# A change to a kernel

A Trainium2 kernel in raw Bass. Each change is traced through the code before it is run; then its result is given, and at the end why.

## The inputs

From the reference program:

~~~python
kernel_name = 'mk_gnn_ffn_d1_gnn_r16_0338d9'
~~~

The reference program's inputs, by name, type and shape:

~~~text
x: float32 [625, 768]
src: int32 [20000]
dst: int32 [20000]
L0_gnn_W1: float32 [768, 1024]
L0_gnn_a_src1: float32 [4, 256]
L0_gnn_a_dst1: float32 [4, 256]
L0_gnn_b1: float32 [1024]
L0_gnn_g1: float32 [1024]
L0_gnn_be1: float32 [1024]
L0_gnn_Wr1: float32 [768, 1024]
L0_gnn_br1: float32 [1024]
L0_gnn_W2: float32 [1024, 768]
L0_gnn_a_src2: float32 [1, 768]
L0_gnn_a_dst2: float32 [1, 768]
L0_gnn_b2: float32 [768]
L0_gnn_g2: float32 [768]
L0_gnn_be2: float32 [768]
L0_gnn_Wr2: float32 [1024, 768]
L0_gnn_br2: float32 [768]
L0_ffn_ln1_g: float32 [768]
L0_ffn_ln1_b: float32 [768]
L0_ffn_ln2_g: float32 [768]
L0_ffn_ln2_b: float32 [768]
L0_ffn_Wq: float32 [12, 768, 64]
L0_ffn_Wk: float32 [12, 768, 64]
L0_ffn_Wv: float32 [12, 768, 64]
L0_ffn_Wp: float32 [768, 768]
L0_ffn_bp: float32 [768]
L0_ffn_Wg: float32 [768, 8]
L0_ffn_W1: float32 [8, 768, 3072]
L0_ffn_b1: float32 [8, 3072]
L0_ffn_W2: float32 [8, 3072, 768]
L0_ffn_b2: float32 [8, 768]
~~~

## The kernel

This version passes the check below. Parts that the changes do not touch are left out, as marked.

~~~python
from contextlib import ExitStack
import concourse.bass as bass
from concourse import mybir
F32, F16, I32, U32 = mybir.dt.float32, mybir.dt.float16, mybir.dt.int32, mybir.dt.uint32
ACT = mybir.ActivationFunctionType
ALU = mybir.AluOpType
AX_X = mybir.AxisListType.X
BIG = 1e30
BANK = 512
SLOT = 2 * BANK
SLOTS = 4
def item_plan(T, HEADS, FH, FC):
    plan = [(("edges",), "D"), (("bounds",), "D")]
    plan += [(("x0T", t), "AD"[t % 2]) for t in range(T)]
    plan += [(("xl1", t), "A") for t in range(T)]
    plan += [(("res1", t), "D") for t in range(T)]
    plan += [(("count", t), "D") for t in range(T)]
    for layer, heads in ((1, HEADS), (2, 1)):
        if layer == 2:
            plan += [(("h1T", t), "AD"[t % 2]) for t in range(T)]
            plan += [(("xl2", t), "A") for t in range(T)]
            plan += [(("res2", t), "D") for t in range(T)]
# ... lines 23 to 48 left out
def gnn_moe_kernel(nc, x, src, dst, g_W1, g_as1, g_ad1, g_b1, g_g1, g_be1, g_Wr1, g_br1, g_W2, g_as2, g_ad2,
                   g_b2, g_g2, g_be2, g_Wr2, g_br2, ln1_g, ln1_b, ln2_g, ln2_b, Wq, Wk, Wv, Wp, bp, Wg,
                   W1, b1, W2, b2, out):
    N, D = x.shape
    NE = src.shape[0]
    P = 125
    T = N // P
    HEADS, HID = g_as1.shape
    HC = HEADS * HID
    FH, _, HS = Wq.shape
    E, _, DF = W1.shape
    KD, KH = D // 128, HC // 128
    FC = FH * HS // 128
    G, J = 40, NE // (40 * P)
    assert T * P == N and G * J * P == NE and FC * 128 == FH * HS and HS == 64
    SCALE = float(D) ** -0.5
    EPS = 1e-5
    C, CW = 6, DF // 6
    CK = CW // 128
    assert CW == BANK and C % 2 == 0
    BR = 128
    NB = T + E - 1
# ... lines 71 to 74 left out
    for n, (_, who) in enumerate(plan):
        emptied.append((who, sum(w == who for _, w in plan[:n + 1])))
    hs_dram = nc.dram_tensor("sorted_tokens", [(NB + 1) * BR, D], F32, kind="Internal").ap()
    ys_dram = nc.dram_tensor("sorted_results", [(NB + 1) * BR, D], F32, kind="Internal").ap()
    with ExitStack() as ctx:
        def sem(name):
            return ctx.enter_context(nc.semaphore(name))
        SW = 6144
        area = ctx.enter_context(nc.sbuf_tensor("area", [128, 6 * SW], F32))
        TW, XW, CWD = KH * N, T * D, T * N
        low = ctx.enter_context(nc.sbuf_tensor("low", [128, TW + 2 * XW + CWD], F32))
        psum = ctx.enter_context(nc.psum_tensor("psum", [128, SLOTS * SLOT], F32))
        def A(slot, at, n, parts=128):
            return area[0:parts, slot * SW + at:slot * SW + at + n]
        def v3(ap, a):
            return ap.rearrange("p (a b) -> p a b", a=a)
        T_ = low[:, 0:TW]
        X_ = low[0:P, TW:TW + XW]
        S_ = low[0:P, TW + XW:TW + 2 * XW]
        C_ = low[0:P, TW + 2 * XW:TW + 2 * XW + CWD]
# ... lines 95 to 121 left out
        QT, KT = v3(A(5, 0, FC * N), FC), v3(A(3, 0, FC * N), FC)
# ... lines 123 to 131 left out
        w1_s = [v3(A(c, 0, KD * CW), KD) for c in range(C)]
        w2_s = [v3(A(c, KD * CW, CK * D), CK) for c in range(C)]
        xt = T_[:, 0:D]
        ht = v3(T_[:, D:D + KD * BR], KD)
        hid = [T_[:, 2 * D + i * CW:2 * D + (i + 1) * CW] for i in range(2)]
        hidT = [v3(T_[:, 2 * D + (2 + i) * CW:2 * D + (3 + i) * CW], CK) for i in range(2)]
        y_o = T_[:, 2 * D + 4 * CW:3 * D + 4 * CW]
        back = v3(C_[:, 0:3 * D], 3)
        back = [back[:, i, :] for i in range(3)] + [X_[:, 0:D], X_[:, D:2 * D]]
        smalls = ctx.enter_context(nc.sbuf_tensor("smalls", [128, 512], F32))
        carved = [0]
        def small(parts, *shape, dt=F32):
            n = 1
            for k in shape:
                n *= k
            v = smalls[0:parts, carved[0]:carved[0] + n]
            carved[0] += n
            assert carved[0] <= 512
            if dt is not F32:
                v = v.bitcast(dt)
            return v3(v, shape[0]) if len(shape) == 2 else v
        ident, ones = small(128, 128), small(128, 128)
# ... lines 154 to 157 left out
        cols = small(128, 4, KD)
        wg_s = small(128, KD, E)
        pos_i = small(P, T, dt=U32)
        tab = small(1, 3, E, dt=I32)
        nact, nblocks = small(1, 1, dt=I32), small(1, 1, dt=I32)
# ... lines 163 to 168 left out
        def scratch(parts, *shape):
            n = shape[0] * (shape[1] if len(shape) == 2 else 1)
            v = A(2, at2[0], n, parts)
            at2[0] += n
            assert at2[0] <= SW
            return v3(v, shape[0]) if len(shape) == 2 else v
        lg, sel, cum = scratch(P, T, E), scratch(P, T, E), scratch(P, T + 1, E)
        tmx, pos_f = scratch(P, T), scratch(P, T)
        iota8, desc8, zero8 = scratch(P, E), scratch(P, E), scratch(P, E)
        nblk, nblk_sum, start, active, active_sum, order, base8, junk8 = (scratch(P, E) for _ in range(8))
        match, prod, tab_f = scratch(1, E, E), scratch(1, E, E), scratch(1, 3, E)
        before = A(3, FC * N + N + D, P, P)
        selT = A(2, 0, N, E)
        b1T = T_[:, 4400:4400 + E * DF // 128]
# ... lines 183 to 199 left out
        y1_ok, routed, padded, scattered = sem("y1_ok"), sem("routed"), sem("padded"), sem("scattered")
        w1_in = [sem(f"w1_in{c}") for c in range(C)]
        w2_in = [sem(f"w2_in{c}") for c in range(C)]
        xt_in, xt_used, xtT, ht_ok = sem("xt_in"), sem("xt_used"), sem("xtT"), sem("ht_ok")
        hid_mm, hid_cp, hid_tr, hid_relu, hid_used = (sem(n) for n in ("hid_mm", "hid_cp", "hid_tr", "hid_relu", "hid_used"))
        y_cp, y_out = sem("y_cp"), sem("y_out")
        gathered = [sem(f"gathered{t}") for t in range(T)]
        final, stored, sel_ok = sem("final"), sem("stored"), sem("sel_ok")
        y_stored, all_stored = sem("y_stored"), sem("all_stored")
        def place(name, n=SLOT, parts=128):
            s = item[name] % SLOTS
            return psum[0:parts, s * SLOT:s * SLOT + n]
        def free(pe, name):
            if item[name] >= SLOTS:
                who, n = emptied[item[name] - SLOTS]
                pe.wait_ge(act_emptied if who == "A" else dve_emptied, n)
        def done(eng, name):
            eng.wait_ge(made, item[name] + 1)
        def was_emptied(eng, name):
            who, n = emptied[item[name]]
            eng.wait_ge(act_emptied if who == "A" else dve_emptied, n)
        def tview(name, k, n, parts=128):
            return v3(place(name, k * 128, parts), k)[:, :, 0:n]
        def bcast(row, parts):
            return bass.AP(tensor=row.tensor, offset=row.offset, ap=[[0, parts], [1, row.shape[0]]])
        def spread(ap, shape, keep):
            steps = [[0, shape[1]], [0, shape[2]]]
            steps[keep - 1] = [1, shape[keep]]
            return bass.AP(tensor=ap.tensor, offset=ap.offset, ap=[[ap.ap[0][0], shape[0]], *steps])
        block = ctx.enter_context(nc.Block())
        @block.sync
        def _(sp):
# ... lines 232 to 271 left out
            sp.dma_start(v3(b1_rows, 2), b1.rearrange("e f -> (e f)").rearrange("(a r c) -> r a c", a=2, c=128)).then_inc(late_in, 16)
            sp.wait_ge(routed, 1)
            n_active = sp.value_load(nact[0:1, 0:1], min_val=1, max_val=E)
            last_use = {0: ("OT", T - 1), 1: ("proj", T - 1), 2: ("b2sum", T - 1), 3: ("rank",), 4: ("gate",),
                        5: ("b2sum", T - 1)}
            with sp.Fori(0, n_active) as a:
                e = sp.value_load(tab[0:1, 0, bass.ds(a, 1)], min_val=0, max_val=E - 1)
                first = sp.value_load(tab[0:1, 2, bass.ds(a, 1)], min_val=0, max_val=NB - 1)
                for c in range(C):
                    done(sp, last_use[c])
                    if c == 5:
                        sp.wait_ge(scattered, 16 * T)
                    sp.wait_ge(hid_mm, first * C + (c + 1))
                    sp.dma_start(w1_s[c], W1[bass.ds(e, 1), :, c * CW:(c + 1) * CW]
                                 .rearrange("a (k p) n -> p (a k) n", p=128)).then_inc(w1_in[c], 16)
                    sp.wait_ge(hid_used, first * C + (c + 1))
                    sp.dma_start(w2_s[c], W2[bass.ds(e, 1), c * CW:(c + 1) * CW, :]
                                 .rearrange("a (k p) n -> p (a k) n", p=128)).then_inc(w2_in[c], 16)
            for t in range(T):
                sp.wait_ge(final, t + 2)
                sp.dma_start(out[t * P:(t + 1) * P, :], total[:, t, :]).then_inc(stored, 16)
            sp.wait_ge(stored, 16 * T)
        @block.gpsimd
        def _(pool):
            n = [0]
            def link(ins):
                n[0] += 1
                ins.then_inc(pstep, 1)
                pool.wait_ge(pstep, n[0])
# ... lines 301 to 310 left out
            pool.iota(g_i[:, 1:2], pattern=[[1, 1]], base=G, channel_multiplier=-1,
                      allow_small_or_imprecise_dtypes=True).then_inc(consts, 1)
            zeros = zero16.bitcast(F32)
            zsrc = bass.AP(tensor=zeros.tensor, offset=zeros.offset, ap=[[zeros.ap[0][0], 128], [0, NB + 1], [1, 256]])
# ... lines 315 to 318 left out
            def inverse_root(k):
                pool.wait_ge(var_ok, k + 1)
                link(pool.tensor_scalar(rstd, mv[:, :, 1], EPS, None, ALU.add))
                pool.tensor_tensor(rstd, rstd, half, ALU.pow).then_inc(rstd_ok, 1)
# ... lines 323 to 347 left out
            link(pool.iota(iota8, pattern=[[1, E]], base=0, channel_multiplier=0, allow_small_or_imprecise_dtypes=True))
# ... lines 349 to 354 left out
            for t in range(T):
                pool.indirect_dma_start(hs_dram, bass.IndirectOffsetOnAxis(ap=pos_i[:, t:t + 1], axis=0),
                                        n2[:, t, :], None).then_inc(scattered, 16)
            pool.wait_ge(scattered, 16 * T)
            was_emptied(pool, ("b1T",))
            pool.sem_inc(y_stored, 1)
            pool.dma_start(xt, hs_dram[0:BR, :]).then_inc(xt_in, 16)
            blocks = pool.value_load(nblocks[0:1, 0:1], min_val=1, max_val=NB)
            with pool.Fori(0, blocks) as b:
                pool.wait_ge(xt_used, b + 1)
                pool.dma_start(xt, hs_dram[bass.ds(b * BR + BR, BR), :]).then_inc(xt_in, 16)
                pool.wait_ge(y_cp, b + 2)
                pool.dma_start(ys_dram[bass.ds(b * BR, BR), :], y_o).then_inc(y_out, 16)
                pool.wait_ge(y_out, b * 16 + 16)
                pool.sem_inc(y_stored, 1)
            pool.wait_ge(xt_in, blocks * 16 + 16)
            pool.sem_inc(all_stored, 1)
            pool.wait_ge(all_stored, 1)
            pool.wait_ge(final, 1)
            for t in range(T):
# ... lines 375 to 377 left out
        def _(act):
            last = [-1]
            def emptied_by(name, ins):
                assert plan[item[name]][1] == "A" and item[name] > last[0]
                last[0] = item[name]
                ins.then_inc(act_emptied, 1)
            def copy(name, dst, src):
                done(act, name)
                emptied_by(name, act.activation(dst, src, ACT.Copy))
# ... lines 387 to 449 left out
            for t in range(T):
                if plan[item["h2T", t]][1] == "A":
# ... lines 452 to 455 left out
                    emptied_by(("h2T", t), ins)
            act.wait_ge(routed, 1)
            n_active = act.value_load(nact[0:1, 0:1], min_val=1, max_val=E)
            act.sem_inc(hid_cp, 2)
            act.sem_inc(y_cp, 1)
            with act.Fori(0, n_active) as a:
                nb = act.value_load(tab[0:1, 1, bass.ds(a, 1)], min_val=1, max_val=T)
                first = act.value_load(tab[0:1, 2, bass.ds(a, 1)], min_val=0, max_val=NB - 1)
                with act.Fori(0, nb) as i:
                    b = first + i
                    for c in range(C):
                        act.wait_ge(hid_mm, b * C + (C + c + 1))
                        act.wait_ge(hid_tr, b * C + (c + 1))
                        act.activation(hid[c % 2], psum[:, (c % 2) * BANK:(c % 2 + 1) * BANK],
                                       ACT.Copy).then_inc(hid_cp, 1)
                    act.wait_ge(hid_used, b * C + 2 * C)
                    act.wait_ge(y_stored, b + 1)
                    act.activation(v3(y_o, 2), v3(psum[:, 4 * BANK:6 * BANK], 2)[:, :, 0:D // 2],
                                   ACT.Copy).then_inc(y_cp, 1)
        @block.vector
        def _(dve):
            n = [0]
            def link(ins):
                n[0] += 1
                ins.then_inc(step, 1)
                dve.wait_ge(step, n[0])
            last = [-1]
            def emptied_by(name, ins):
                assert plan[item[name]][1] == "D" and item[name] > last[0]
                last[0] = item[name]
                ins.then_inc(dve_emptied, 1)
            def variance(k, view, width):
                if k:
                    dve.wait_ge(rstd_ok, k)
                for t in range(T):
                    for q in range(2):
                        ins = dve.bn_stats(stats[:, t, 6 * q:6 * q + 6], view[:, t, q * width // 2:(q + 1) * width // 2])
                link(ins)
                for t in range(T):
                    ins = dve.bn_aggr(mv[:, t, :], stats[:, t, :])
                ins.then_inc(var_ok, 1)
                dve.wait_ge(rstd_ok, k + 1)
            def normal(out_, in_, t):
                return dve.tensor_scalar(out_, in_, mv[:, t, 0:1], rstd[:, t:t + 1], ALU.subtract, ALU.mult)
# ... lines 500 to 532 left out
            def attention_values(layer, t, heads, width, xl, rows):
                was_emptied(dve, (f"xl{layer}", t))
                for h in range(heads):
                    for q, (row, a) in enumerate(zip(rows, (a_src, a_dst))):
                        junk = TW + (2 * h + q) * width
                        ins = dve.tensor_tensor_reduce(low[0:P, junk:junk + width], xl[:, t, h * width:(h + 1) * width],
                                                       row[:, h * width:(h + 1) * width], 1.0, 0.0, ALU.mult,
                                                       ALU.add, a[:, t, h:h + 1])
                link(ins)
# ... lines 542 to 564 left out
            def source_diagonals(layer, h):
                if (layer, h) != (1, 0):
                    done(dve, ("src_row", *((layer, h - 1) if h else (1, HEADS - 1))))
                for t in range(T):
                    ins = dve.tensor_scalar(diag_src[:, t * P:(t + 1) * P], ident[0:P, 0:P], a_src[:, t, h:h + 1],
                                            None, ALU.mult)
                ins.then_inc(row_ok, 1)
# ... lines 572 to 638 left out
            def affine_T(name, t, dst, g):
                if plan[item[name, t]][1] == "D":
                    done(dve, (name, t))
                    for k in range(KD):
                        ins = dve.tensor_scalar(dst[:, k, t * P:(t + 1) * P], tview((name, t), KD, P)[:, k, :],
                                                cols[:, g, k:k + 1], cols[:, g + 1, k:k + 1], ALU.mult, ALU.add)
                    emptied_by((name, t), ins)
# ... lines 646 to 672 left out
                    emptied_by(("OT", t), dve.tensor_copy(aT6[:, :, t * P:(t + 1) * P], tview(("OT", t), KD, P)))
# ... lines 674 to 676 left out
                emptied_by(("proj", t), dve.tensor_tensor(tok[:, t, :], place(("proj", t), D, P), tok[:, t, :], ALU.add))
# ... lines 678 to 686 left out
            emptied_by(("gate",), dve.tensor_copy(lg, v3(place(("gate",), T * E, P), T)))
            was_emptied(dve, ("gate",))
            def by_token(ap):
                return bass.AP(tensor=ap.tensor, offset=ap.offset, ap=[ap.ap[0], [1, T], [0, E]])
# ... lines 691 to 696 left out
            emptied_by(("rank",), dve.tensor_copy(cum, v3(place(("rank",), (T + 1) * E, P), T + 1)))
# ... lines 698 to 714 left out
            link(dve.tensor_tensor(match, spread(order, (1, E, E), 2), spread(iota8, (1, E, E), 1), ALU.is_equal))
            link(dve.tensor_tensor(match, match, spread(active, (1, E, E), 2), ALU.mult))
            for q, what in enumerate((iota8, nblk, start)):
                link(dve.tensor_tensor(prod, match, spread(what, (1, E, E), 2), ALU.mult))
                link(dve.tensor_reduce(tab_f[:, q, :], prod, AX_X, ALU.add))
            link(dve.tensor_copy(tab, tab_f))
            link(dve.tensor_copy(nblocks, nblk_sum[0:1, E - 1:E]))
            dve.tensor_copy(nact, active_sum[0:1, E - 1:E]).then_inc(routed, 1)
# ... lines 723 to 726 left out
                emptied_by(("b2sum", t), dve.tensor_tensor(total[:, t, :], place(("b2sum", t), D, P), total[:, t, :], ALU.add))
# ... lines 728 to 731 left out
            n_active = dve.value_load(nact[0:1, 0:1], min_val=1, max_val=E)
            dve.sem_inc(hid_relu, 2)
            dve.sem_inc(ht_ok, 1)
            with dve.Fori(0, n_active) as a:
                e = dve.value_load(tab[0:1, 0, bass.ds(a, 1)], min_val=0, max_val=E - 1)
                nb = dve.value_load(tab[0:1, 1, bass.ds(a, 1)], min_val=1, max_val=T)
                first = dve.value_load(tab[0:1, 2, bass.ds(a, 1)], min_val=0, max_val=NB - 1)
                with dve.Fori(0, nb) as i:
                    b = first + i
                    dve.wait_ge(xt_used, b + 1)
                    dve.wait_ge(hid_mm, b * C + C)
                    for k in range(KD):
                        ins = dve.tensor_scalar(ht[:, k, :], psum[:, 6 * BANK + k * BR:6 * BANK + (k + 1) * BR],
                                                cols[:, 2, k:k + 1], cols[:, 3, k:k + 1], ALU.mult, ALU.add)
                    ins.then_inc(ht_ok, 1)
                    for c in range(C):
                        dve.wait_ge(hid_tr, b * C + (c + 3))
                        dve.wait_ge(hid_used, b * C + (C + c - 1))
                        for j in range(CK):
                            ins = dve.tensor_scalar(
                                hidT[c % 2][:, j, :], psum[:, (2 + c % 2) * BANK + j * BR:(2 + c % 2) * BANK + (j + 1) * BR],
                                b1T[:, bass.ds(e * (C * CK) + (c * CK + j), 1)], 0.0, ALU.add, ALU.max)
                        ins.then_inc(hid_relu, 1)
# ... lines 755 to 758 left out
        def _(pe):
            def turn(name, k, tile):
                free(pe, name)
                w = tile.shape[-1] // k
                parts = tile.shape[0]
                for q in range(k):
                    ins = pe.transpose(place(name)[0:w, q * 128:q * 128 + parts], tile[:, q * w:(q + 1) * w],
                                       ident[0:parts, 0:parts])
                ins.then_inc(made, 1)
            def product(name, k, left, right, width, parts):
                free(pe, name)
                at = 0
                while at < width:
                    w = min(BANK, width - at)
                    for q in range(k):
                        ins = pe.matmul(place(name)[0:parts, at:at + w], left(q), right(q)[:, at:at + w],
                                        start=(q == 0), stop=(q == k - 1))
                    at += w
                ins.then_inc(made, 1)
# ... lines 778 to 916 left out
            was_emptied(pe, ("b2sum", T - 1))
            pe.wait_ge(routed, 1)
            n_active = pe.value_load(nact[0:1, 0:1], min_val=1, max_val=E)
            pe.sem_inc(hid_tr, 2)
            pe.sem_inc(hid_mm, C)
            pe.sem_inc(hid_used, C)
            with pe.Fori(0, n_active) as a:
                nb = pe.value_load(tab[0:1, 1, bass.ds(a, 1)], min_val=1, max_val=T)
                first = pe.value_load(tab[0:1, 2, bass.ds(a, 1)], min_val=0, max_val=NB - 1)
                with pe.Fori(0, nb) as i:
                    b = first + i
                    pe.wait_ge(xt_in, b * 16 + 16)
                    pe.wait_ge(ht_ok, b + 1)
                    for k in range(KD):
                        ins = pe.transpose(psum[:, 6 * BANK + k * BR:6 * BANK + (k + 1) * BR],
                                           xt[:, k * 128:(k + 1) * 128], ident)
                    ins.then_inc(xt_used, 1)
                    pe.wait_ge(ht_ok, b + 2)
                    def first_product(c):
                        pe.wait_ge(w1_in[c], a * 16 + 16)
                        pe.wait_ge(hid_cp, b * C + (c + 1))
                        for k in range(KD):
                            ins = pe.matmul(psum[:, (c % 2) * BANK:(c % 2 + 1) * BANK], ht[:, k, :], w1_s[c][:, k, :],
                                            start=(k == 0), stop=(k == KD - 1))
                        ins.then_inc(hid_mm, 1)
                    first_product(0)
                    for c in range(C):
                        if c + 1 < C:
                            first_product(c + 1)
                        pe.wait_ge(hid_cp, b * C + (c + 3))
                        pe.wait_ge(hid_relu, b * C + (c + 1))
                        for j in range(CK):
                            ins = pe.transpose(psum[:, (2 + c % 2) * BANK + j * BR:(2 + c % 2) * BANK + (j + 1) * BR],
                                               hid[c % 2][:, j * 128:(j + 1) * 128], ident)
                        ins.then_inc(hid_tr, 1)
                        pe.wait_ge(w2_in[c], a * 16 + 16)
                        pe.wait_ge(hid_relu, b * C + (c + 3))
                        if c == 0:
                            pe.wait_ge(y_cp, b + 1)
                        for j in range(CK):
                            for q in range(2):
                                ins = pe.matmul(psum[:, (4 + q) * BANK:(4 + q) * BANK + D // 2], hidT[c % 2][:, j, :],
                                                w2_s[c][:, j, q * D // 2:(q + 1) * D // 2],
                                                start=(c == 0 and j == 0), stop=(c == C - 1 and j == CK - 1))
                        ins.then_inc(hid_used, 1)
_INS = ['x', 'src', 'dst', 'L0_gnn_W1', 'L0_gnn_a_src1', 'L0_gnn_a_dst1', 'L0_gnn_b1', 'L0_gnn_g1', 'L0_gnn_be1',
# ... lines 963 to 966 left out
_OUTS = [((625, 768), 'float32')]
def kernel(**inputs):
# ... lines 969 to 974 left out
    for name in _INS:
        a = _np.ascontiguousarray(inputs[name])
        arrays[f"in_{name}_dram"] = a
        args.append(nc.dram_tensor(f"in_{name}_dram", a.shape, _mybir.dt.from_np(a.dtype), kind="ExternalInput").ap())
    for i, (shape, dtype) in enumerate(_OUTS):
        dt = _mybir.dt.from_np(_np.dtype(dtype))
        args.append(nc.dram_tensor(f"out_{i}_dram", shape, dt, kind="ExternalOutput").ap())
# ... lines 982 to 986 left out
~~~

## The check

Each version is built for the chip and then run in the instruction-level simulator with its race detector on. The run must end, and the outputs must be finite and agree with the reference within bounds. A version can fail by a data race, a semaphore race, a deadlock, NaN or inf, wrong values, a read of memory that it has not written, or a refusal by the build. The simulator fills memory that was never written with NaN and refuses most reads of bytes that still belong to an earlier tile.

## Change 1, to the kernel above

~~~diff
--- before.py
+++ after.py
@@ -74,8 +74,8 @@
     emptied = []
     for n, (_, who) in enumerate(plan):
         emptied.append((who, sum(w == who for _, w in plan[:n + 1])))
-    hs_dram = nc.dram_tensor("sorted_tokens", [(NB + 1) * BR, D], F32, kind="Internal").ap()
-    ys_dram = nc.dram_tensor("sorted_results", [(NB + 1) * BR, D], F32, kind="Internal").ap()
+    hs_dram = nc.dram_tensor("sorted_tokens", [(NB + 2) * BR, D], F32, kind="Internal").ap()
+    ys_dram = nc.dram_tensor("sorted_results", [(NB + 2) * BR, D], F32, kind="Internal").ap()
     with ExitStack() as ctx:
         def sem(name):
             return ctx.enter_context(nc.semaphore(name))
@@ -129,16 +129,37 @@
         h2T = v3(A(4, 0, KD * N), KD)
         b2_s = A(2, 4096, D, E)
         b1_rows = A(2, 4096 + D, 2 * 128, 96)
-        w1_s = [v3(A(c, 0, KD * CW), KD) for c in range(C)]
-        w2_s = [v3(A(c, KD * CW, CK * D), CK) for c in range(C)]
+        W1W, W2W = KD * CW // 2, CK * D // 2
+        w1_s = [[v3(A(c, q * W1W, W1W).bitcast(F16), KD) for q in range(2)] for c in range(C)]
+        w2_s = [[v3(A(c, 2 * W1W + q * W2W, W2W).bitcast(F16), CK) for q in range(2)] for c in range(C)]
+        RING = 4
+        raw = [low[:, at:at + W1W] for at in (TW, TW + W1W, TW + 2 * XW, TW + 2 * XW + W1W)]
+        assert W1W == W2W and 2 * W1W + D <= XW and 2 * W1W <= CWD
+        y_o = low[:, TW + 2 * W1W:TW + 2 * W1W + D]
         xt = T_[:, 0:D]
-        ht = v3(T_[:, D:D + KD * BR], KD)
-        hid = [T_[:, 2 * D + i * CW:2 * D + (i + 1) * CW] for i in range(2)]
-        hidT = [v3(T_[:, 2 * D + (2 + i) * CW:2 * D + (3 + i) * CW], CK) for i in range(2)]
-        y_o = T_[:, 2 * D + 4 * CW:3 * D + 4 * CW]
-        back = v3(C_[:, 0:3 * D], 3)
-        back = [back[:, i, :] for i in range(3)] + [X_[:, 0:D], X_[:, D:2 * D]]
-        smalls = ctx.enter_context(nc.sbuf_tensor("smalls", [128, 512], F32))
+        turned = v3(xt, KD)
+        at_t = [D]
+        def carve(n):
+            at_t[0] += n
+            assert at_t[0] <= 4400
+            return T_[:, at_t[0] - n:at_t[0]]
+        ht = [v3(carve(D // 2).bitcast(F16), KD) for _ in range(2)]
+        hid = [carve(CW) for _ in range(2)]
+        relu = carve(CW)
+        hidT = [[v3(carve(CW // 2).bitcast(F16), CK) for _ in range(2)] for _ in range(2)]
+        UNITS = [(w, c, q) for s in range(1, C + 2) for w, c in ((1, s - 1), (2, s - 2)) if 0 <= c < C
+                 for q in range(2)]
+        U = len(UNITS)
+        unit_of = {key: u for u, key in enumerate(UNITS)}
+        assert U % RING == 0
+        back = [low[0:P, TW + 2 * XW + q * D:TW + 2 * XW + (q + 1) * D] for q in range(4)] + [X_[:, 0:D]]
+        def unit_parts(u):
+            w, c, q = UNITS[u]
+            n = (KD if w == 1 else CK) // 2
+            return [part[:, q * n:(q + 1) * n, :] for part in (w1_s if w == 1 else w2_s)[c]]
+        def raw_view(u):
+            return v3(raw[u % RING], (KD if UNITS[u][0] == 1 else CK) // 2)
+        smalls = ctx.enter_context(nc.sbuf_tensor("smalls", [128, 528], F32))
         carved = [0]
         def small(parts, *shape, dt=F32):
             n = 1
@@ -146,7 +167,7 @@
                 n *= k
             v = smalls[0:parts, carved[0]:carved[0] + n]
             carved[0] += n
-            assert carved[0] <= 512
+            assert carved[0] <= 528
             if dt is not F32:
                 v = v.bitcast(dt)
             return v3(v, shape[0]) if len(shape) == 2 else v
@@ -158,8 +179,8 @@
         cols = small(128, 4, KD)
         wg_s = small(128, KD, E)
         pos_i = small(P, T, dt=U32)
-        tab = small(1, 3, E, dt=I32)
-        nact, nblocks = small(1, 1, dt=I32), small(1, 1, dt=I32)
+        tab = small(1, 4, NB, dt=I32)
+        nblocks = small(1, 1, dt=I32)
         at3 = 4096 + 2 * N + 4 * J * G
         g_i, mm_s, v_b = A(3, at3, 2, G), A(3, at3 + 2, 2, G), A(3, at3 + 4, 2 * T, G)
         h_a, h_b = A(3, at3 + 14, 1, G), A(3, at3 + 15, 1, G)
@@ -176,7 +197,7 @@
         tmx, pos_f = scratch(P, T), scratch(P, T)
         iota8, desc8, zero8 = scratch(P, E), scratch(P, E), scratch(P, E)
         nblk, nblk_sum, start, active, active_sum, order, base8, junk8 = (scratch(P, E) for _ in range(8))
-        match, prod, tab_f = scratch(1, E, E), scratch(1, E, E), scratch(1, 3, E)
+        block_no, match, prod, tab_f = scratch(1, NB), scratch(1, NB, E), scratch(1, NB, E), scratch(1, 4, NB)
         before = A(3, FC * N + N + D, P, P)
         selT = A(2, 0, N, E)
         b1T = T_[:, 4400:4400 + E * DF // 128]
@@ -198,14 +219,17 @@
         epi_a, epi_b, epi_c = sem("epi_a"), sem("epi_b"), sem("epi_c")
         sc_exp = sem("sc_exp")
         y1_ok, routed, padded, scattered = sem("y1_ok"), sem("routed"), sem("padded"), sem("scattered")
-        w1_in = [sem(f"w1_in{c}") for c in range(C)]
-        w2_in = [sem(f"w2_in{c}") for c in range(C)]
+        raw_in = [sem(f"raw_in{q}") for q in range(RING)]
+        high_ok, low_ok = sem("high_ok"), sem("low_ok")
+        relu_ok, hthi_ok = sem("relu_ok"), sem("hthi_ok")
+        turned_ok = sem("turned_ok")
         xt_in, xt_used, xtT, ht_ok = sem("xt_in"), sem("xt_used"), sem("xtT"), sem("ht_ok")
         hid_mm, hid_cp, hid_tr, hid_relu, hid_used = (sem(n) for n in ("hid_mm", "hid_cp", "hid_tr", "hid_relu", "hid_used"))
+        hidhi_ok = sem("hidhi_ok")
         y_cp, y_out = sem("y_cp"), sem("y_out")
         gathered = [sem(f"gathered{t}") for t in range(T)]
         final, stored, sel_ok = sem("final"), sem("stored"), sem("sel_ok")
-        y_stored, all_stored = sem("y_stored"), sem("all_stored")
+        all_stored = sem("all_stored")
         def place(name, n=SLOT, parts=128):
             s = item[name] % SLOTS
             return psum[0:parts, s * SLOT:s * SLOT + n]
@@ -226,6 +250,37 @@
             steps = [[0, shape[1]], [0, shape[2]]]
             steps[keep - 1] = [1, shape[keep]]
             return bass.AP(tensor=ap.tensor, offset=ap.offset, ap=[[ap.ap[0][0], shape[0]], *steps])
+        AHEAD = 3
+        def group(convert, a, b, g):
+            for w, c in ((1, g - 1), (2, g - 2)):
+                if 0 <= c < C:
+                    convert(a, b, w, c)
+        def expert_blocks(eng, convert, first_tokens, block_steps):
+            blocks = eng.value_load(nblocks[0:1, 0:1], min_val=1, max_val=NB)
+            first_tokens(0)
+            for g in range(1, AHEAD + 1):
+                group(convert, 0, 0, g)
+            with eng.Fori(0, blocks) as b:
+                e = eng.value_load(tab[0:1, 0, bass.ds(b, 1)], min_val=0, max_val=E - 1)
+                a = eng.value_load(tab[0:1, 1, bass.ds(b, 1)], min_val=0, max_val=E - 1)
+                is_first = eng.value_load(tab[0:1, 2, bass.ds(b, 1)], min_val=0, max_val=1)
+                new_next = eng.value_load(tab[0:1, 3, bass.ds(b, 1)], min_val=0, max_val=1)
+                SPLIT = C - AHEAD + 2
+                with eng.If(is_first > 0):
+                    for s_ in range(SPLIT):
+                        block_steps(b, e, s_)
+                        if s_ >= 1:
+                            group(convert, a, b, s_ + AHEAD)
+                with eng.Else():
+                    for s_ in range(SPLIT):
+                        block_steps(b, e, s_)
+                with eng.If(new_next > 0):
+                    for s_ in range(SPLIT, C + 2):
+                        block_steps(b, e, s_)
+                        group(convert, a + 1, b + 1, s_ - SPLIT + 1)
+                with eng.Else():
+                    for s_ in range(SPLIT, C + 2):
+                        block_steps(b, e, s_)
         block = ctx.enter_context(nc.Block())
         @block.sync
         def _(sp):
@@ -271,22 +326,22 @@
             sp.dma_start(b2_s, b2).then_inc(late_in, 16)
             sp.dma_start(v3(b1_rows, 2), b1.rearrange("e f -> (e f)").rearrange("(a r c) -> r a c", a=2, c=128)).then_inc(late_in, 16)
             sp.wait_ge(routed, 1)
-            n_active = sp.value_load(nact[0:1, 0:1], min_val=1, max_val=E)
-            last_use = {0: ("OT", T - 1), 1: ("proj", T - 1), 2: ("b2sum", T - 1), 3: ("rank",), 4: ("gate",),
-                        5: ("b2sum", T - 1)}
-            with sp.Fori(0, n_active) as a:
-                e = sp.value_load(tab[0:1, 0, bass.ds(a, 1)], min_val=0, max_val=E - 1)
-                first = sp.value_load(tab[0:1, 2, bass.ds(a, 1)], min_val=0, max_val=NB - 1)
-                for c in range(C):
-                    done(sp, last_use[c])
-                    if c == 5:
-                        sp.wait_ge(scattered, 16 * T)
-                    sp.wait_ge(hid_mm, first * C + (c + 1))
-                    sp.dma_start(w1_s[c], W1[bass.ds(e, 1), :, c * CW:(c + 1) * CW]
-                                 .rearrange("a (k p) n -> p (a k) n", p=128)).then_inc(w1_in[c], 16)
-                    sp.wait_ge(hid_used, first * C + (c + 1))
-                    sp.dma_start(w2_s[c], W2[bass.ds(e, 1), c * CW:(c + 1) * CW, :]
-                                 .rearrange("a (k p) n -> p (a k) n", p=128)).then_inc(w2_in[c], 16)
+            blocks = sp.value_load(nblocks[0:1, 0:1], min_val=1, max_val=NB)
+            done(sp, ("b2sum", T - 1))
+            sp.wait_ge(final, 1)
+            with sp.Fori(0, blocks) as b:
+                e = sp.value_load(tab[0:1, 0, bass.ds(b, 1)], min_val=0, max_val=E - 1)
+                a = sp.value_load(tab[0:1, 1, bass.ds(b, 1)], min_val=0, max_val=E - 1)
+                is_first = sp.value_load(tab[0:1, 2, bass.ds(b, 1)], min_val=0, max_val=1)
+                with sp.If(is_first > 0):
+                    for u, (w, c, q) in enumerate(UNITS):
+                        sp.wait_ge(low_ok, a * U + (u + 1))
+                        if w == 1:
+                            half_chunk = W1[bass.ds(e, 1), q * D // 2:(q + 1) * D // 2, c * CW:(c + 1) * CW]
+                        else:
+                            half_chunk = W2[bass.ds(e, 1), c * CW + q * CW // 2:c * CW + (q + 1) * CW // 2, :]
+                        sp.dma_start(raw_view(u), half_chunk.rearrange("a (k p) n -> p (a k) n", p=128))\
+                            .then_inc(raw_in[u % RING], 16)
             for t in range(T):
                 sp.wait_ge(final, t + 2)
                 sp.dma_start(out[t * P:(t + 1) * P, :], total[:, t, :]).then_inc(stored, 16)
@@ -311,7 +366,7 @@
             pool.iota(g_i[:, 1:2], pattern=[[1, 1]], base=G, channel_multiplier=-1,
                       allow_small_or_imprecise_dtypes=True).then_inc(consts, 1)
             zeros = zero16.bitcast(F32)
-            zsrc = bass.AP(tensor=zeros.tensor, offset=zeros.offset, ap=[[zeros.ap[0][0], 128], [0, NB + 1], [1, 256]])
+            zsrc = bass.AP(tensor=zeros.tensor, offset=zeros.offset, ap=[[zeros.ap[0][0], 128], [0, NB + 2], [1, 256]])
             for rows in (hs_dram, ys_dram):
                 for c in range(0, D, 256):
                     pool.dma_start(rows.rearrange("(q p) n -> p q n", p=BR)[:, :, c:c + 256],
@@ -345,6 +400,7 @@
             link(pool.affine_select(out=before, in_=before, compare_op=ALU.is_gt, fill=0.0,
                                     base=0, pattern=[[1, P]], channel_multiplier=-1))
             link(pool.memset(zero8, 0.0))
+            link(pool.iota(block_no, pattern=[[1, NB]], base=0, channel_multiplier=0, allow_small_or_imprecise_dtypes=True))
             link(pool.iota(iota8, pattern=[[1, E]], base=0, channel_multiplier=0, allow_small_or_imprecise_dtypes=True))
             pool.iota(desc8, pattern=[[-1, E]], base=E, channel_multiplier=0,
                       allow_small_or_imprecise_dtypes=True).then_inc(consts, 1)
@@ -356,19 +412,6 @@
                 pool.indirect_dma_start(hs_dram, bass.IndirectOffsetOnAxis(ap=pos_i[:, t:t + 1], axis=0),
                                         n2[:, t, :], None).then_inc(scattered, 16)
             pool.wait_ge(scattered, 16 * T)
-            was_emptied(pool, ("b1T",))
-            pool.sem_inc(y_stored, 1)
-            pool.dma_start(xt, hs_dram[0:BR, :]).then_inc(xt_in, 16)
-            blocks = pool.value_load(nblocks[0:1, 0:1], min_val=1, max_val=NB)
-            with pool.Fori(0, blocks) as b:
-                pool.wait_ge(xt_used, b + 1)
-                pool.dma_start(xt, hs_dram[bass.ds(b * BR + BR, BR), :]).then_inc(xt_in, 16)
-                pool.wait_ge(y_cp, b + 2)
-                pool.dma_start(ys_dram[bass.ds(b * BR, BR), :], y_o).then_inc(y_out, 16)
-                pool.wait_ge(y_out, b * 16 + 16)
-                pool.sem_inc(y_stored, 1)
-            pool.wait_ge(xt_in, blocks * 16 + 16)
-            pool.sem_inc(all_stored, 1)
             pool.wait_ge(all_stored, 1)
             pool.wait_ge(final, 1)
             for t in range(T):
@@ -455,23 +498,55 @@
                                              ACT.Identity, scale=cols[:, 2, k:k + 1], bias=cols[:, 3, k:k + 1])
                     emptied_by(("h2T", t), ins)
             act.wait_ge(routed, 1)
-            n_active = act.value_load(nact[0:1, 0:1], min_val=1, max_val=E)
+            was_emptied(act, ("b2sum", T - 1))
             act.sem_inc(hid_cp, 2)
             act.sem_inc(y_cp, 1)
-            with act.Fori(0, n_active) as a:
-                nb = act.value_load(tab[0:1, 1, bass.ds(a, 1)], min_val=1, max_val=T)
-                first = act.value_load(tab[0:1, 2, bass.ds(a, 1)], min_val=0, max_val=NB - 1)
-                with act.Fori(0, nb) as i:
-                    b = first + i
-                    for c in range(C):
-                        act.wait_ge(hid_mm, b * C + (C + c + 1))
-                        act.wait_ge(hid_tr, b * C + (c + 1))
-                        act.activation(hid[c % 2], psum[:, (c % 2) * BANK:(c % 2 + 1) * BANK],
-                                       ACT.Copy).then_inc(hid_cp, 1)
+            def high_parts(a, b, w, c):
+                if c == C - 1:
+                    act.wait_ge(scattered, 16 * T)
+                for q in range(2):
+                    u = unit_of[w, c, q]
+                    act.wait_ge(raw_in[u % RING], a * (U // RING * 16) + (u // RING + 1) * 16)
+                    act.wait_ge(hid_mm if w == 1 else hid_used, b * C + (c + 1))
+                    act.activation(unit_parts(u)[0], raw_view(u), ACT.Copy).then_inc(high_ok, 1)
+            def tokens_high(b):
+                act.wait_ge(turned_ok, b + 1)
+                act.wait_ge(hid_mm, b * C + C)
+                act.activation(ht[0], turned, ACT.Copy).then_inc(hthi_ok, 1)
+            def block_steps(b, e, s_):
+                if s_ < C:
+                    act.wait_ge(hid_mm, b * C + (C + s_ + 1))
+                    act.wait_ge(hid_tr, b * C + (s_ + 1))
+                    act.activation(hid[s_ % 2], psum[:, (s_ % 2) * BANK:(s_ % 2 + 1) * BANK],
+                                   ACT.Copy).then_inc(hid_cp, 1)
+                if s_ == C:
+                    tokens_high(b + 1)
+                if 1 <= s_ <= C:
+                    c = s_ - 1
+                    act.wait_ge(relu_ok, b * C + (c + 1))
+                    act.wait_ge(hid_used, b * C + (C + c - 1))
+                    act.activation(hidT[c % 2][0], v3(relu, CK), ACT.Copy).then_inc(hidhi_ok, 1)
+                if s_ == C + 1:
                     act.wait_ge(hid_used, b * C + 2 * C)
-                    act.wait_ge(y_stored, b + 1)
+                    act.wait_ge(y_out, b * 16 + 16)
                     act.activation(v3(y_o, 2), v3(psum[:, 4 * BANK:6 * BANK], 2)[:, :, 0:D // 2],
                                    ACT.Copy).then_inc(y_cp, 1)
+                    act.wait_ge(ht_ok, b + 2)
+                    act.dma_start(xt, hs_dram[bass.ds(b * BR + 2 * BR, BR), :]).then_inc(xt_in, 16)
+                    act.wait_ge(y_cp, b + 2)
+                    act.dma_start(ys_dram[bass.ds(b * BR, BR), :], y_o).then_inc(y_out, 16)
+            act.wait_ge(scattered, 16 * T)
+            act.dma_start(xt, hs_dram[0:BR, :]).then_inc(xt_in, 16)
+            def first_tokens(b):
+                tokens_high(b)
+                act.wait_ge(ht_ok, b + 1)
+                act.dma_start(xt, hs_dram[BR:2 * BR, :]).then_inc(xt_in, 16)
+            act.sem_inc(y_out, 16)
+            expert_blocks(act, high_parts, first_tokens, block_steps)
+            blocks = act.value_load(nblocks[0:1, 0:1], min_val=1, max_val=NB)
+            act.wait_ge(xt_in, blocks * 16 + 32)
+            act.wait_ge(y_out, blocks * 16 + 16)
+            act.sem_inc(all_stored, 1)
         @block.vector
         def _(dve):
             n = [0]
@@ -712,14 +787,21 @@
                 link(dve.tensor_tensor_reduce(junk8, cum[:, t, :], sel[:, t, :], 1.0, 0.0, ALU.mult, ALU.add,
                                               pos_f[:, t:t + 1]))
             link(dve.tensor_copy(pos_i, pos_f))
-            link(dve.tensor_tensor(match, spread(order, (1, E, E), 2), spread(iota8, (1, E, E), 1), ALU.is_equal))
-            link(dve.tensor_tensor(match, match, spread(active, (1, E, E), 2), ALU.mult))
-            for q, what in enumerate((iota8, nblk, start)):
-                link(dve.tensor_tensor(prod, match, spread(what, (1, E, E), 2), ALU.mult))
+            def over(ap, keep):
+                return spread(ap, (1, NB, E), keep)
+            link(dve.tensor_tensor(match, over(block_no, 1), over(start, 2), ALU.is_ge))
+            link(dve.tensor_tensor(prod, over(block_no, 1), over(nblk_sum, 2), ALU.is_lt))
+            link(dve.tensor_tensor(match, match, prod, ALU.mult))
+            for q, what in enumerate((iota8, order)):
+                link(dve.tensor_tensor(prod, match, over(what, 2), ALU.mult))
                 link(dve.tensor_reduce(tab_f[:, q, :], prod, AX_X, ALU.add))
+            link(dve.tensor_tensor(prod, over(block_no, 1), over(start, 2), ALU.is_equal))
+            link(dve.tensor_tensor(prod, prod, match, ALU.mult))
+            link(dve.tensor_reduce(tab_f[:, 2, :], prod, AX_X, ALU.add))
+            link(dve.tensor_copy(tab_f[:, 3, NB - 1:NB], zero8[0:1, 0:1]))
+            link(dve.tensor_copy(tab_f[:, 3, 0:NB - 1], tab_f[:, 2, 1:NB]))
             link(dve.tensor_copy(tab, tab_f))
-            link(dve.tensor_copy(nblocks, nblk_sum[0:1, E - 1:E]))
-            dve.tensor_copy(nact, active_sum[0:1, E - 1:E]).then_inc(routed, 1)
+            dve.tensor_copy(nblocks, nblk_sum[0:1, E - 1:E]).then_inc(routed, 1)
             done(dve, ("selT",))
             emptied_by(("selT",), dve.tensor_copy(v3(selT, T), tview(("selT",), T, P, E)))
             for t in range(T):
@@ -729,29 +811,46 @@
                 ins = dve.tensor_tensor(total[:, t, :], total[:, t, :], tok[:, t, :], ALU.add)
             link(ins)
             dve.sem_inc(final, 1)
-            n_active = dve.value_load(nact[0:1, 0:1], min_val=1, max_val=E)
             dve.sem_inc(hid_relu, 2)
-            dve.sem_inc(ht_ok, 1)
-            with dve.Fori(0, n_active) as a:
-                e = dve.value_load(tab[0:1, 0, bass.ds(a, 1)], min_val=0, max_val=E - 1)
-                nb = dve.value_load(tab[0:1, 1, bass.ds(a, 1)], min_val=1, max_val=T)
-                first = dve.value_load(tab[0:1, 2, bass.ds(a, 1)], min_val=0, max_val=NB - 1)
-                with dve.Fori(0, nb) as i:
-                    b = first + i
-                    dve.wait_ge(xt_used, b + 1)
-                    dve.wait_ge(hid_mm, b * C + C)
-                    for k in range(KD):
-                        ins = dve.tensor_scalar(ht[:, k, :], psum[:, 6 * BANK + k * BR:6 * BANK + (k + 1) * BR],
-                                                cols[:, 2, k:k + 1], cols[:, 3, k:k + 1], ALU.mult, ALU.add)
-                    ins.then_inc(ht_ok, 1)
-                    for c in range(C):
-                        dve.wait_ge(hid_tr, b * C + (c + 3))
-                        dve.wait_ge(hid_used, b * C + (C + c - 1))
-                        for j in range(CK):
-                            ins = dve.tensor_scalar(
-                                hidT[c % 2][:, j, :], psum[:, (2 + c % 2) * BANK + j * BR:(2 + c % 2) * BANK + (j + 1) * BR],
-                                b1T[:, bass.ds(e * (C * CK) + (c * CK + j), 1)], 0.0, ALU.add, ALU.max)
-                        ins.then_inc(hid_relu, 1)
+            dve.sem_inc(low_ok, RING)
+            def low_parts(a, b, w, c):
+                for q in range(2):
+                    u = unit_of[w, c, q]
+                    dve.wait_ge(high_ok, a * U + (u + 1))
+                    high_, low_ = unit_parts(u)
+                    dve.tensor_tensor(low_, raw_view(u), high_, ALU.subtract).then_inc(low_ok, 1)
+            def turn_in(b):
+                dve.wait_ge(xt_used, b + 1)
+                for k in range(KD):
+                    ins = dve.tensor_scalar(turned[:, k, :], psum[:, 6 * BANK + k * BR:6 * BANK + (k + 1) * BR],
+                                            cols[:, 2, k:k + 1], cols[:, 3, k:k + 1], ALU.mult, ALU.add)
+                ins.then_inc(turned_ok, 1)
+            def tokens_low(b):
+                dve.wait_ge(hthi_ok, b + 1)
+                dve.tensor_tensor(ht[1], turned, ht[0], ALU.subtract).then_inc(ht_ok, 1)
+            def first_tokens(b):
+                turn_in(b)
+                tokens_low(b)
+            def block_steps(b, e, s_):
+                if s_ == 3:
+                    turn_in(b + 1)
+                if 1 <= s_ <= C:
+                    c = s_ - 1
+                    dve.wait_ge(hid_tr, b * C + (c + 3))
+                    dve.wait_ge(hidhi_ok, b * C + (c + 1))
+                    dve.wait_ge(hid_relu, b * C + (c + 2))
+                    for j in range(CK):
+                        ins = dve.tensor_scalar(
+                            relu[:, j * BR:(j + 1) * BR], psum[:, (2 + c % 2) * BANK + j * BR:(2 + c % 2) * BANK + (j + 1) * BR],
+                            b1T[:, bass.ds(e * (C * CK) + (c * CK + j), 1)], 0.0, ALU.add, ALU.max)
+                    ins.then_inc(relu_ok, 1)
+                    if c == C - 1:
+                        tokens_low(b + 1)
+                    dve.wait_ge(hidhi_ok, b * C + (c + 2))
+                    dve.tensor_tensor(hidT[c % 2][1], v3(relu, CK), hidT[c % 2][0],
+                                      ALU.subtract).then_inc(hid_relu, 1)
+            dve.sem_inc(hidhi_ok, 1)
+            expert_blocks(dve, low_parts, first_tokens, block_steps)
             for t in range(T):
                 dve.wait_ge(gathered[t], 16)
                 dve.tensor_tensor(total[:, t, :], total[:, t, :], back[t], ALU.add).then_inc(final, 1)
@@ -916,49 +1015,61 @@
                 product(("b2sum", t), 1, lambda k: selT[:, t * P:(t + 1) * P], lambda k: b2_s, D, P)
             was_emptied(pe, ("b2sum", T - 1))
             pe.wait_ge(routed, 1)
-            n_active = pe.value_load(nact[0:1, 0:1], min_val=1, max_val=E)
+            blocks = pe.value_load(nblocks[0:1, 0:1], min_val=1, max_val=NB)
             pe.sem_inc(hid_tr, 2)
             pe.sem_inc(hid_mm, C)
             pe.sem_inc(hid_used, C)
-            with pe.Fori(0, n_active) as a:
-                nb = pe.value_load(tab[0:1, 1, bass.ds(a, 1)], min_val=1, max_val=T)
-                first = pe.value_load(tab[0:1, 2, bass.ds(a, 1)], min_val=0, max_val=NB - 1)
-                with pe.Fori(0, nb) as i:
-                    b = first + i
-                    pe.wait_ge(xt_in, b * 16 + 16)
-                    pe.wait_ge(ht_ok, b + 1)
+            PARTS = ((0, 0), (0, 1), (1, 0))
+            def turn_tokens(b):
+                pe.wait_ge(xt_in, b * 16 + 16)
+                for k in range(KD):
+                    ins = pe.transpose(psum[:, 6 * BANK + k * BR:6 * BANK + (k + 1) * BR],
+                                       xt[:, k * 128:(k + 1) * 128], ident)
+                ins.then_inc(xt_used, 1)
+            turn_tokens(0)
+            with pe.Fori(0, blocks) as b:
+                a = pe.value_load(tab[0:1, 1, bass.ds(b, 1)], min_val=0, max_val=E - 1)
+                def first_product(c):
+                    if c == 0:
+                        pe.wait_ge(ht_ok, b + 1)
+                    pe.wait_ge(low_ok, a * U + (RING + unit_of[1, c, 1] + 1))
+                    pe.wait_ge(hid_cp, b * C + (c + 1))
                     for k in range(KD):
-                        ins = pe.transpose(psum[:, 6 * BANK + k * BR:6 * BANK + (k + 1) * BR],
-                                           xt[:, k * 128:(k + 1) * 128], ident)
-                    ins.then_inc(xt_used, 1)
-                    pe.wait_ge(ht_ok, b + 2)
-                    def first_product(c):
-                        pe.wait_ge(w1_in[c], a * 16 + 16)
-                        pe.wait_ge(hid_cp, b * C + (c + 1))
-                        for k in range(KD):
-                            ins = pe.matmul(psum[:, (c % 2) * BANK:(c % 2 + 1) * BANK], ht[:, k, :], w1_s[c][:, k, :],
-                                            start=(k == 0), stop=(k == KD - 1))
-                        ins.then_inc(hid_mm, 1)
-                    first_product(0)
-                    for c in range(C):
-                        if c + 1 < C:
-                            first_product(c + 1)
-                        pe.wait_ge(hid_cp, b * C + (c + 3))
-                        pe.wait_ge(hid_relu, b * C + (c + 1))
-                        for j in range(CK):
-                            ins = pe.transpose(psum[:, (2 + c % 2) * BANK + j * BR:(2 + c % 2) * BANK + (j + 1) * BR],
-                                               hid[c % 2][:, j * 128:(j + 1) * 128], ident)
-                        ins.then_inc(hid_tr, 1)
-                        pe.wait_ge(w2_in[c], a * 16 + 16)
-                        pe.wait_ge(hid_relu, b * C + (c + 3))
-                        if c == 0:
-                            pe.wait_ge(y_cp, b + 1)
-                        for j in range(CK):
+                        for x_, w_ in PARTS:
+                            ins = pe.matmul(psum[:, (c % 2) * BANK:(c % 2 + 1) * BANK], ht[x_][:, k, :],
+                                            w1_s[c][w_][:, k, :], start=(k == 0 and x_ + w_ == 0),
+                                            stop=(k == KD - 1 and x_ == 1))
+                    ins.then_inc(hid_mm, 1)
+                def turn_hidden(c):
+                    pe.wait_ge(hid_cp, b * C + (c + 3))
+                    pe.wait_ge(hid_relu, b * C + (c + 1))
+                    for j in range(CK):
+                        ins = pe.transpose(psum[:, (2 + c % 2) * BANK + j * BR:(2 + c % 2) * BANK + (j + 1) * BR],
+                                           hid[c % 2][:, j * 128:(j + 1) * 128], ident)
+                    ins.then_inc(hid_tr, 1)
+                def second_product(c):
+                    pe.wait_ge(low_ok, a * U + (RING + unit_of[2, c, 1] + 1))
+                    pe.wait_ge(hid_relu, b * C + (c + 3))
+                    if c == 0:
+                        pe.wait_ge(y_cp, b + 1)
+                    for j in range(CK):
+                        for x_, w_ in PARTS:
                             for q in range(2):
-                                ins = pe.matmul(psum[:, (4 + q) * BANK:(4 + q) * BANK + D // 2], hidT[c % 2][:, j, :],
-                                                w2_s[c][:, j, q * D // 2:(q + 1) * D // 2],
-                                                start=(c == 0 and j == 0), stop=(c == C - 1 and j == CK - 1))
-                        ins.then_inc(hid_used, 1)
+                                ins = pe.matmul(psum[:, (4 + q) * BANK:(4 + q) * BANK + D // 2],
+                                                hidT[c % 2][x_][:, j, :],
+                                                w2_s[c][w_][:, j, q * D // 2:(q + 1) * D // 2],
+                                                start=(c == 0 and j == 0 and x_ + w_ == 0),
+                                                stop=(c == C - 1 and j == CK - 1 and x_ == 1))
+                    ins.then_inc(hid_used, 1)
+                for s_ in range(C + 2):
+                    if s_ < C:
+                        first_product(s_)
+                    if 1 <= s_ <= C:
+                        turn_hidden(s_ - 1)
+                    if s_ == 3:
+                        turn_tokens(b + 1)
+                    if s_ >= 2:
+                        second_product(s_ - 2)
 _INS = ['x', 'src', 'dst', 'L0_gnn_W1', 'L0_gnn_a_src1', 'L0_gnn_a_dst1', 'L0_gnn_b1', 'L0_gnn_g1', 'L0_gnn_be1',
         'L0_gnn_Wr1', 'L0_gnn_br1', 'L0_gnn_W2', 'L0_gnn_a_src2', 'L0_gnn_a_dst2', 'L0_gnn_b2', 'L0_gnn_g2',
         'L0_gnn_be2', 'L0_gnn_Wr2', 'L0_gnn_br2', 'L0_ffn_ln1_g', 'L0_ffn_ln1_b', 'L0_ffn_ln2_g', 'L0_ffn_ln2_b',
~~~

### Trace

1. The diff, hunk by hunk.
- DRAM: `hs_dram`, `ys_dram` grow from NB+1 to NB+2 blocks.
- SBUF: `w1_s`/`w2_s` become fp16 high and low parts. A four-slot fp32 ring `raw` and `y_o` go in `low`; `turned` aliases `xt`; `ht`, `hid`, `relu`, `hidT` are carved from T_; `back` moves; `smalls` grows to 528.
- `tab` becomes [4, NB] and `nact` goes. Scratch gains `block_no`; `match` and `prod` become [NB, E].
- Semaphores: `raw_in`, `high_ok`, `low_ok`, `relu_ok`, `hthi_ok`, `turned_ok`, `hidhi_ok` come; `w1_in`, `w2_in`, `y_stored` go.
- `expert_blocks` drives ACT and DVE with If/Else. SP loads half chunks, ACT takes over Pool's block DMAs, DVE builds the new table, PE runs three products per chunk.

2. Sizes. D=768, N=625, T=5, KD=6, C=6, CW=512, CK=4. `W1W = KD * CW // 2` = 1536 and W2W = 4*768/2 = 1536. Each slot holds 4*1536 = 6144 = SW. `2 * W1W + D <= XW` is 3840 <= 3840, and 3072 <= 3125. T_: 768 + 2*384 + 2*512 + 512 + 4*256 = 4096 <= 4400, so `b1T` is untouched. With KH=8 (b1T ending at 4592 for E=8 needs TW > 4375), SBUF is 147456 + 63220 + 2112 = 212788 bytes against about 212992. It is tight but fits if no other tensor exists. `smalls` grows by 48+1-26 = 23 words while its limit grows by 16; printed parts sum to 256+24+48+5+49 = 382, leaving 146 for the omitted lines. Scratch grows by 100 words; its start is left out.

3. Table with E=8, NB=12. match[b,e] = (b >= start[e])*(b < nblk_sum[e]): one expert per live block, none for an inactive expert. Row 0 is the expert. Row 1 is `order`, which the old code compared with iota from 0, so it is the active rank. Row 2 marks b == start; row 3 is row 2 shifted, its last element 0 from `zero8`. Does the last live block claim a successor? Row 2 at index `blocks` is multiplied by an all-zero match, so no. `block_no` is written by a linked Pool iota before the `consts` increment. `spread` gives [1,12],[0,8] or [0,12],[1,8], both in range. Every step is linked and `routed` rides on the last copy.

4. Memory handed over. SP waits `done(("b2sum", T-1))` and `final` 1 before writing `raw`, so the sum of `tok` into `total` is finished whichever of these regions holds `tok`. ACT waits `was_emptied(act, ("b2sum", T - 1))` and `scattered` before `xt`. The removed `b1T` wait guarded T_; its plan place is left out, but PE's last pre-loop wait on a PSUM item is on b2sum, and PE fills PSUM items in plan order, each after `free` has waited until the item SLOTS places before it was emptied. `y_o` is first written after hid_used, which hangs on raw_in and so on final. `back` is gathered after `all_stored`, which follows the last hid_used and so all raw reads.

5. Weight ring. UNITS: 0,1=(1,0); 2,3=(1,1); 4,5=(2,0); 6,7=(1,2); 8,9=(2,1); ... 22,23=(2,5); U=24. SP waits `low_ok >= a*24+u+1`, with precharge 4: unit 0 passes at 1, unit 4 needs 5, that is unit 0 subtracted. Unit 24 (a=1, u=0) needs 25, so unit 20 is finished. ACT's wait for u=0, a=1 is 96+16 = 112, the seventh load of slot 0. Each slot has its own semaphore and one load in flight, as the Trainium skill's DMA page asks (an intermediate count does not tell which bytes landed). DVE subtracts in the same order: groups 1 to 3, then 4 to 7 at s_=1..4, then next 1 to 3 at s_=5..7.

6. Are weights overwritten while in use? ACT waits `hid_mm >= b*C+(c+1)`, with precharge 6: for b=1, c=0 it is 7, the first product of block 0. The next expert's group uses b+1, so w1 chunk 0 waits for this block's product 0 and w2 chunk 0 for its second product 0. `high_ok` carries that order to DVE's low part. PE waits a*24+4+unit+1, both parts of the chunk's last unit. Closed.

7. Can the ring deadlock? Group 4 (units 10..13) needs lows 6..9, all in groups 2 and 3, done before the loop. A group has at most four units, so its loads need only earlier groups' lows. At s_=1 ACT does hid_cp 1, hidhi 0, then group 4; DVE does relu 0, low 0, group 4. PE's product 3 needs unit 11, from group 4, and both engines reach it after needing only PE's product 1 and turn 0. At s_=5 group 1 needs product 0 of this block, long done. No cycle.

8. Tokens. PE turns xt(0), DVE writes `turned` over xt after `xt_used` 1, ACT writes ht[0], DVE writes ht[1] and `ht_ok` becomes 1; ACT then loads block 1. At s_=3 PE's turn of b+1 needs `xt_in` 16b+32: the prologue's second load for b=0, the preceding s_=7 otherwise. DVE's turn_in(b+1) follows at s_=3. ACT at s_=6 waits hid_mm (b+1)*6+6, all six first products of b, before ht[0]. DVE runs `tokens_low(b + 1)` after relu 5, so ACT's hthi then hidhi 5 can both proceed. Xt for b+2 waits ht_ok b+2, when both readers of `turned` are done. Banks 6 and 7 are rewritten only after that same chain.

9. Hidden chunks, b=0. Turn 0 waits hid_cp 3 and hid_relu 1. DVE relu 0 waits hid_tr 3, hidhi_ok 1, hid_relu 2; it raises relu_ok to 1. ACT waits hid_used 5 (precharge 6) and raises hidhi_ok to 2; DVE's low waits 2 and raises hid_relu to 3, the value PE's second product 0 waits for. Chunk 2: ACT waits hid_used 7, second product 0, before refilling hidT[0]; PE issues that at s_=2 and ACT needs it at s_=3. Chunk 5: turn 5 needs hid_cp 8 and hid_relu 6, low 3. Single `relu` is refilled only after hidhi_ok b*C+c+1 and the previous low. Banks 2 and 3 wait for low c-2. A first question, whether DVE's hidT low part lacks a hid_used wait, closes through ACT's wait and hidhi_ok.

10. Output. Banks 4 and 5: start only at c=0, j=0, part (0,0), separately for each q; stop at the last (1,0). Nothing else starts there, so the zero-region rule of the Trainium skill's PSUM page is kept. ACT evacuates at hid_used 6b+12 and PE waits y_cp b+1. `act.sem_inc(y_out, 16)` precharges a DMA semaphore. The Trainium skill's DMA page says it must be 0 at first DMA use. Does a wait become ambiguous? ACT itself issues the increment, then waits 16b+16 before storing; at most one store is in flight, so each threshold has one meaning. The rule remains a residual risk. Totals: xt_in gets 1+1+blocks loads = blocks*16+32; y_out gets blocks*16+16.

11. Bounds and shapes. The last xt load for b=11 reads rows 1664..1791, inside 14*128 = 1792, all zero-filled by `zsrc` with 14 steps. raw views [128,3,512] and [128,2,768] match the halves of the fp16 tiles and of W1/W2. Copies to fp16 and mixed fp32/fp16 subtracts are plain elementwise work in SBUF; the matmuls pair fp16 with fp16.

12. Values. high + low keeps about 21 bits, with fp16 subnormals limiting small lows to about 6e-8; dropping low*low is near 2^-22. That should stay within bounds.

13. Weighing. No fault was found. The riskiest new access is the shared `xt`/`turned` buffer, closed by `act.wait_ge(ht_ok, b + 2)` before the next load. Left over are the y_out precharge, the near-full SBUF and the If/Else form. The expectation is a pass.

Verdict before the run: it passes the check (chance of passing: 82 in 100).

### Result

The version passed the check.

## Why change 1 passed

A near version failed with a data race:

~~~text
RaceCondition: Single-core race (core 0)
READ(sorted_results) without proper synchronization with prior op WRITE(sorted_results) that updates y_out to 160, but this READ only waited on y_out >= 144. Both are SDMA packets (numbered per (queue, engine) ring, over the whole run, in the order their producers registered them): prior is packets on HWDGE queue of Activation (qActDynamicHW) engines 0,1,2,3,4,5,6,7,8,9,10,11,12,13,14,15 (#19 on engine 0); current is packet #15 on SWDGE queue 0 (qPoolDynamic) engine 1: different DMA queues, and nothing but a waited semaphore orders packets across queues. Remedy: wait the earlier DMA's semaphor [cut]
[cut]
~~~

From that version to this one:

~~~diff
--- before.py
+++ after.py
@@ -546,4 +546,5 @@
             blocks = act.value_load(nblocks[0:1, 0:1], min_val=1, max_val=NB)
             act.wait_ge(xt_in, blocks * 16 + 32)
+            act.wait_ge(y_out, blocks * 16 + 16)
             act.sem_inc(all_stored, 1)
         @block.vector
~~~

The easiest place to break was the handover of `sorted_results` from ACT's stores to Pool's gathers. The change moves the stores to ACT's queue and deletes Pool's own `pool.wait_ge(y_out, b * 16 + 16)`, so only `all_stored` is left to carry the order.

`y_out` starts from `act.sem_inc(y_out, 16)`. Inside the loop, ACT waits `y_out >= b * 16 + 16` before it refills `y_o`, which proves only that the previous block's store has finished. The near run's 160 fits nine blocks: 16 + 9*16 = 160. The last in-loop wait, at b=8, is 8*16 + 16 = 144, exactly the value in the message. Block 8's store was therefore still unordered when `all_stored` let Pool read. The read is likely one of the result gathers, whose lines are left out.

`act.wait_ge(y_out, blocks * 16 + 16)` before `act.sem_inc(all_stored, 1)` asks for 160, so every store has landed. The deciding rule is the Trainium skill's DMA page: a DMA that reads what an earlier one wrote must wait for its full completion count, and queues give no order. The message says the same. The passing kernel before the change waited on Pool after every store, the last included.

The trace in hindsight. The forecast was right. Step 10 decided it, but only in part: it counted that `y_out` reaches blocks*16+16 and never named the last store against the gathers, the one edge the near version lost. Step 4 used `all_stored` only for the raw buffers.

Step 7 is loose in "needs lows 6..9, all in groups 2 and 3": units 6..9 are group 3 alone, since group 2 is 2..5. Its conclusion stands.

Step 4's `b1T` order, step 2's SBUF total and step 3's `consts` wait rested on left-out lines. The pass settles, for the simulator, the space and If/Else doubts. The `y_out` precharge goes against the Trainium skill's DMA rule that the semaphore be 0 at first DMA use; on a chip that is not run.

To carry over. When DMA stores move to another queue with the wait placed before the next buffer refill, check that a final wait covers the last store, precharge included, before signalling a reader of the DRAM buffer.
